# A change to a kernel

A Trainium2 kernel in Tile for eight cores. Each change is traced through the code before it is run; then its result is given, and at the end why.

## The inputs

From the reference program:

~~~python
kernel_name = 'mk_seq_postln_d1_jaxref_r4_cfb98f'
_drawn_inputs = setup_float32
def setup_float32(seed: int=0):
    np.random.seed(seed)
    _w = jnp.asarray
    def _L0_attn_setup():
        import jax, jax.numpy as jnp
        import numpy as np
        B, T, C = (8, 512, 256)
        key = jax.random.key(0)
        ks = jax.random.split(key, 5)
        s_in = 1.0 / np.sqrt(C)
        s3 = 1.0 / np.sqrt(3 * C)
        return {'x': jax.random.normal(ks[0], (B, T, C), dtype=jnp.float32), 'w_attn': jax.random.normal(ks[1], (C, 3 * C), dtype=jnp.float32) * s_in, 'b_attn': jnp.zeros((3 * C,), dtype=jnp.float32), 'w_proj': jax.random.normal(ks[2], (C, C), dtype=jnp.float32) * s_in, 'b_proj': jnp.zeros((C,), dtype=jnp.float32)}
    _L0_attn_in = _L0_attn_setup()
    def _L0_ffn_setup():
        import jax, jax.numpy as jnp
        import numpy as np
        CAPACITY_RATIO = 0.75
        key = jax.random.key(0)
        k1, k2, k3 = jax.random.split(key, 3)
        B, L, D = (4, 2048, 256)
        x = jax.random.normal(k1, (B, L, D), dtype=jnp.float32)
        w_router = jax.random.normal(k2, (D,), dtype=jnp.float32) * 0.02
        w_block = jax.random.normal(k3, (D, D), dtype=jnp.float32) * 0.02
        return {'x': x, 'w_router': w_router, 'w_block': w_block}
    _L0_ffn_in = _L0_ffn_setup()
    _d = {'L0_attn_x': _L0_attn_in['x'], 'L0_attn_w_attn': _L0_attn_in['w_attn'], 'L0_attn_b_attn': _L0_attn_in['b_attn'], 'L0_attn_w_proj': _L0_attn_in['w_proj'], 'L0_attn_b_proj': _L0_attn_in['b_proj'], 'L0_ffn_w_router': _L0_ffn_in['w_router'], 'L0_ffn_w_block': _L0_ffn_in['w_block']}
    _x0 = _d['L0_attn_x']
    _d['L0_attn_x'] = jax.random.normal(jax.random.fold_in(jax.random.key(0), 1), (2, 4096, 256), dtype=_x0.dtype)
    del _x0
    return _d
def setup_float32(seed=0):
    import zlib
    import numpy as np
    out = dict(_drawn_inputs(seed))
    spreads = {'L0_attn_b_attn': (0.0, 0.1), 'L0_attn_b_proj': (0.0, 0.1)}
    factors = {}
    for name, (base, spread) in spreads.items():
        noise = np.random.default_rng([zlib.crc32(name.encode()), seed]).standard_normal(out[name].shape)
        drawn = base * np.exp(spread * noise) if base else spread * noise
        out[name] = jnp.asarray(drawn.astype(out[name].dtype))
    for name, factor in factors.items():
        out[name] = (out[name] * factor).astype(out[name].dtype)
    return out
def setup_inputs():
    return {k: jnp.asarray(v).astype(jnp.bfloat16) for k, v in setup_float32(0).items()}
~~~

## The kernel

This version passes the check below. Lines that stand in the diff are not repeated here, as marked.

~~~python
from concourse import mybir, bass
import concourse.tile as tile
from concourse.libnrt import PhysicalAddress, logical_to_physical_core_id
from concourse.kernels.custom_comms.operand import get_peer_info
F32 = mybir.dt.float32
BF = mybir.dt.bfloat16
I32 = mybir.dt.int32
A = mybir.AluOpType
AF = mybir.ActivationFunctionType
ET = mybir.EngineType
AX = mybir.AxisListType
GROUPS = [list(range(8))]
KSEL = 3072
EPS = 1e-5
VW = 260
GC = 0.044715
GK = 0.7978845608028654
SAFE = 55.0
def input_shard_spec():
    return {}
def _phys(arm, r):
    p = logical_to_physical_core_id(arm.logical - arm.logical % 8 + r, arm.node_id_4, trn_type="TRN2")
    return PhysicalAddress.from_phys(p, node_id=arm.node_id_4) if isinstance(p, int) else p
def kernel(tc, ins, outs):
    nc = tc.nc
    x = ins["L0_attn_x"]
    out = outs[0]
    w_attn, b_attn = ins["L0_attn_w_attn"], ins["L0_attn_b_attn"]
    w_proj, b_proj = ins["L0_attn_w_proj"], ins["L0_attn_b_proj"]
# ... lines 30 to 36 stand in the diff
            tc.psum_pool(name="psM", bufs=1) as psM, \
            tc.manual_schedule():
        pid = nc.sync.partition_id()
        wqk_in = cp.tile([128, 2, 512], BF, name="wqk_in")
        wv_in = cp.tile([128, 2, 256], BF, name="wv_in")
        wp = cp.tile([128, 2, 256], BF, name="wp")
        wblk = cp.tile([128, 2, 256], BF, name="wblk")
        bq = cp.tile([128, 2], BF, name="bq")
        bv = cp.tile([128, 2], BF, name="bv")
        bp = cp.tile([1, 256], BF, name="bp")
        wr = cp.tile([1, 256], BF, name="wr")
        xc = [cp.tile([128, 4, 256], BF, name=f"xc{b}") for b in range(2)]
        xo = [cp.tile([128, 4, 256], BF, name=f"xo{b}") for b in range(2)]
        wa3 = w_attn.rearrange("(h p) n -> p h n", p=128)
        xc_view = [x[b].rearrange("(g r p) c -> r p g c", g=4, r=8, p=128) for b in range(2)]
        xo_view = [x[b].rearrange("(g p r) c -> r p g c", g=4, p=128, r=8) for b in range(2)]
        def ld(t, view):
            nc.sync.dma_start(out=t[:], in_=view[bass.ds(pid, 1)].rearrange("r p g c -> p (r g) c"))
        S.dma_start(out=wqk_in[:], in_=wa3[:, :, 0:512])
        ld(xc[0], xc_view[0])
        ld(xo[0], xo_view[0])
        S.dma_start(out=wv_in[:], in_=wa3[:, :, 512:768])
        nc.sync.dma_start(out=wp[:], in_=w_proj.rearrange("(h p) n -> p h n", p=128))
        ld(xc[1], xc_view[1])
        S.dma_start(out=bq[:], in_=b_attn[0:256].rearrange("(h p) -> p h", p=128))
        ld(xo[1], xo_view[1])
        nc.sync.dma_start(out=bv[:], in_=b_attn[512:768].rearrange("(h p) -> p h", p=128))
        nc.sync.dma_start(out=bp[:], in_=b_proj.rearrange("(o n) -> o n", o=1))
        nc.sync.dma_start(out=wr[:], in_=w_r.rearrange("(o n) -> o n", o=1))
        nc.sync.dma_start(out=wblk[:], in_=w_b.rearrange("(h p) n -> p h n", p=128))
        onesb = cp.tile([128, 128], BF, name="onesb")
        V.memset(onesb[:], 1.0)
        ident = cp.tile([128, 128], BF, name="ident")
        G.affine_select(ident[:], onesb[:], [[-1, 128]], A.is_equal, 0.0, base=0, channel_multiplier=1)
        ones32 = cp.tile([128, 128], F32, name="ones32")
        V.memset(ones32[:], 1.0)
        halfb = cp.tile([128, 1], BF, name="halfb")
        V.memset(halfb[:], 0.5)
        pidv = V.partition_id()
        rtab = cp.tile([128, 8], F32, name="rtab")
        G.iota(rtab[:], [[1, 8]], base=0, channel_multiplier=0, allow_small_or_imprecise_dtypes=True)
        rcol = cp.tile([128, 1], F32, name="rcol")
        V.tensor_copy(rcol[:], rtab[:, bass.ds(pidv, 1)])
        ident32 = cp.tile([128, 128], F32, name="ident32")
        G.affine_select(ident32[:], ones32[:], [[-1, 128]], A.is_equal, 0.0, base=0, channel_multiplier=1)
# ... lines 82 to 90 stand in the diff
        GT = [cp.tile([128, 2, 512], BF, name=f"GT{b}") for b in range(2)]
# ... lines 92 to 310 stand in the diff
        ffn_done = [0, 0]
        for b in range(2):
            G.memset(cnt[b][:], 0.0)
        npb = [0]
        def emit_S(grp):
            b, g, kind, gp = grp
            ps = psS.tile([128, 8, 128], F32, name="s")
            q0 = g * 128
# ... lines 319 to 346 stand in the diff
            if kind == "A":
                if part == 1:
# ... lines 349 to 367 stand in the diff
            V.scalar_tensor_tensor(h_[:], av[:, 0:256], rD[:, 0:1], xb[b][:, g, :], A.mult, A.add)
# ... lines 369 to 386 stand in the diff
            G.tensor_scalar(r2[:], rp[:, 0:1], 2.0, None, A.mult)
            yield
            x1b = wk.tile([128, 256], BF, name="x1b")
            S.activation(x1b[:], h_[:], AF.Identity, bias=nb[:, 0:1], scale=rp[:, 0:1])
            dg = wk.tile([128, 128], F32, name="dg")
            V.tensor_scalar(dg[:], ident32[:], sc[b][e][:, ei:ei + 1], None, A.mult)
            G.tensor_scalar(yu[b][g][:], h_[:], rp[:, 1:2], nb[:, 1:2], A.mult, A.add)
            yield
            pr = psM.tile([128, 128], F32, name="m")
            T.matmul(pr[:], ones32[:], dg[:], start=True, stop=True)
            S.copy(row[b][:, g * 128:(g + 1) * 128], pr[:])
            yield
            pt = psM.tile([128, 2, 128], BF, name="m")
            for h in range(2):
                T.transpose(pt[:, h, :], x1b[:, h * 128:(h + 1) * 128], ident[:])
            x1T = wk.tile([128, 2, 128], BF, name="x1T")
            V.tensor_copy(x1T[:], pt[:])
            yield
            u = psM.tile([128, 256], F32, name="u")
            for h in range(2):
                T.matmul(u[:], x1T[:, h, :], wblk[:, h, :], start=h == 0, stop=h == 1)
            sq = wk.tile([128, 256], F32, name="sq")
            S.activation(sq[:], u[:], AF.Square)
            V.scalar_tensor_tensor(sq[:], sq[:], 1.0 / GC, u[:], A.add, A.mult)
            yield
            th = sq
            S.activation(th[:], sq[:], AF.Tanh, scale=GK * GC)
            yield
            V.scalar_tensor_tensor(th[:], th[:], 1.0, u[:], A.add, A.mult)
            z = wk.tile([128, 256], F32, name="z")
            V.scalar_tensor_tensor(z[:], h_[:], r2[:, 0:1], th[:], A.mult, A.add)
            bs2 = wk.tile([128, 6], F32, name="bs2")
            mv2 = wk.tile([128, 2], F32, name="mv2")
            V.bn_stats(bs2[:], z[:])
            V.bn_aggr(mv2[:], bs2[:])
            rz = wk.tile([128, 1], F32, name="rz")
            nz = wk.tile([128, 1], F32, name="nz")
            G.tensor_scalar(rz[:], mv2[:, 1:2], 4.0 * EPS, None, A.add)
            G.tensor_tensor(rz[:], rz[:], mhalf[:, 0:1], A.pow)
            G.tensor_scalar(nz[:], rz[:], mv2[:, 0:1], -1.0, A.mult, A.mult)
            yield
            ys = z
# ... lines 429 to 486 stand in the diff
                cc.wait_inc(cc.sems[0], inc, acquire=[sx[b][e][:]])
# ... lines 488 to 496 stand in the diff
        def finish(b):
            for n in range(4):
                V.tensor_scalar(sel[b][:, n:n + 1], cnt[b][:, n:n + 1], KSEL - 0.25 - nhalf[b][n], None, A.is_lt)
            ov = out[b].rearrange("(g p r) c -> g p r c", g=4, p=128)
            with tc.collective(replica_groups=GROUPS, shared_outs=[t[:] for t in rb[b]], sems=4, stream=f"send{b}") as cc:
                for g in range(4):
                    V.scalar_tensor_tensor(rb[b][g][:, 0, :], dz[b][g][:], sel[b][:, g:g + 1], yu[b][g][:], A.mult, A.add)
                for arm in tc.SwitchCoreId([ET.Pool, ET.SP]):
                    me = arm.logical % 8
                    root = _phys(arm, 0)
                    if me:
                        p = get_peer_info(arm.pa, root)
                        for g in range(4):
                            cc.remote_dma(rb[b][g][:, me], rb[b][g][:, 0], remote_sem=cc.sems[g], pid=p.peer_pid,
                                          routing_id=p.peer_routing_id, dma_engine_mask=p.peer_dma_mask)
                    else:
                        n = sum(bin(get_peer_info(_phys(arm, r), root).peer_dma_mask).count("1") for r in range(1, 8))
                        cc.wait_entry_barrier(synchronizes=[t[:] for t in rb[b]])
                        for g in range(4):
                            cc.wait_inc(cc.sems[g], n, acquire=[rb[b][g][:]])
                            nc.sync.dma_start(out=ov[g], in_=rb[b][g][:])
            yield
        def advance():
            for gen in list(gens):
                try:
                    next(gen)
                except StopIteration:
                    gens.remove(gen)
        groups = []
        for b in range(2):
            for g in range(4):
                groups += [(b, g, "A", g), (b, g, "B", g)] + [(b, g, "F", gp) for gp in range(g)]
        pend = None
        def run_AV(pend, last):
            pg, pP = pend
            emit_AV(pg, pP, 0, last)
            if pg[2] == "F":
                advance()
            emit_AV(pg, pP, 1, last)
# ... lines 536 to 546 stand in the diff
            advance()
~~~

## The check

Each version is built for the chip and then run in the instruction-level simulator with its race detector on. The run must end, and the outputs must be finite and agree with the reference within bounds. A version can fail by a data race, a semaphore race, a deadlock, NaN or inf, wrong values, a read of memory that it has not written, or a refusal by the build. The simulator fills memory that was never written with NaN and refuses most reads of bytes that still belong to an earlier tile. Tile gives a tile its slot at its first write; tiles of one tag take their slots in the order in which the code first writes them, while other ready work may be reordered; a deadlock over slots is found when the kernel is built.

## Change 1, to the kernel above

~~~diff
--- before.py
+++ after.py
@@ -30,7 +30,7 @@
     w_r, w_b = ins["L0_ffn_w_router"], ins["L0_ffn_w_block"]
     V, S, G, T = nc.vector, nc.scalar, nc.gpsimd, nc.tensor
     with tc.sbuf_pool(name="const", bufs=1) as cp, \
-            tc.sbuf_pool(name="pp", bufs=3) as pp, \
+            tc.sbuf_pool(name="pp", bufs=3) as pp, tc.sbuf_pool(name="cmp", bufs=4) as cmp_, \
             tc.sbuf_pool(name="wk", bufs=2) as wk, tc.sbuf_pool(name="w1", bufs=1) as w1, \
             tc.psum_pool(name="psS", bufs=2) as psS, \
             tc.psum_pool(name="psA", bufs=2) as psA, \
@@ -82,9 +82,15 @@
         mhalf = cp.tile([128, 2], F32, name="mhalf")
         V.memset(mhalf[:], -0.5)
         PB = [cp.tile([128, 4, 128], BF, name=f"PB{i}") for i in range(2)]
-        xTx = [[cp.tile([128, 8, 256], BF, name=f"xTx{b}{g}") for g in range(4)] for b in range(2)]
-        Vx = [[cp.tile([128, 8, VW], BF, name=f"Vx{b}{g}") for g in range(4)] for b in range(2)]
-        nmall = cp.tile([128, 8, 2], F32, name="nmall")
+        mio = w1.tile([128, 4, 64], F32, name="big2")
+        G.iota(mio[:], [[-128, 4], [8, 64]], base=0, channel_multiplier=-1, allow_small_or_imprecise_dtypes=True)
+        riota = cp.tile([128, 128], F32, name="riota")
+        G.iota(riota[:], [[1, 128]], base=0, channel_multiplier=-8, allow_small_or_imprecise_dtypes=True)
+        gtab = cp.tile([128, 4], F32, name="gtab")
+        G.iota(gtab[:], [[1024, 4]], base=0, channel_multiplier=0, allow_small_or_imprecise_dtypes=True)
+        XT = [cp.tile([128, 4, 8, 256], BF, name=f"XT{b}") for b in range(2)]
+        VX = [cp.tile([128, 4, 8, VW], BF, name=f"VX{b}") for b in range(2)]
+        nmall = [cp.tile([128, 8, 1], F32, name=f"nmall{b}") for b in range(2)]
         vo = [cp.tile([128, 4, VW], BF, name=f"vo{b}") for b in range(2)]
         xcT = [cp.tile([128, 4, 2, 128], BF, name=f"xcT{b}") for b in range(2)]
         xoT = [cp.tile([128, 2, 512], BF, name=f"xoT{b}") for b in range(2)]
@@ -92,219 +98,252 @@
         xb = [cp.tile([128, 4, 256], F32, name=f"xb{b}") for b in range(2)]
         xn2 = cp.tile([128, 2, 4], F32, name="xn2")
         nm = cp.tile([128, 2], F32, name="nm")
-        ALL = [t[:] for b in range(2) for t in xTx[b] + Vx[b]] + [nmall[:]]
-        with tc.collective(replica_groups=GROUPS, shared_outs=ALL, sems=17) as cc:
-            sem_of = {}
-            incs = []
-            def bcast(k, dst, src):
-                inc = cc.remote_dma_broadcast_einops(dst[:], src, remote_sem=cc.sems[k], repeat="R p f -> S p R f")
-                incs.append((k, inc, dst))
+        def xT(b, g, j, h):
+            return XT[b][:, g, j, h * 128:(h + 1) * 128]
+        slots = {"m": psM, "u": psM, "s": psS, "av": psA}
+        def pt_(tag, shape, dt):
+            return slots[tag].tile(shape, dt, name=tag)
+        def evac(eng, o, i):
+            V.tensor_copy(o, i) if eng == "v" else S.copy(o, i)
+        def transp_c(b, gp, tag, eng):
+            ps = pt_(tag, [128, 2, 2, 128], BF)
+            for k in range(2):
+                for h in range(2):
+                    T.transpose(ps[:, k, h, :], xc[b][:, 2 * gp + k, h * 128:(h + 1) * 128], ident[:])
+            evac(eng, xcT[b][:, 2 * gp:2 * gp + 2], ps[:])
+        def transp_o(b, h, tag, eng):
+            ps = pt_(tag, [128, 512], BF)
+            for g in range(4):
+                T.transpose(ps[:, g * 128:(g + 1) * 128], xo[b][:, g, h * 128:(h + 1) * 128], ident[:])
+            evac(eng, xoT[b][:, h, :], ps[:])
+        def make_G(b, ch, tag, eng):
+            ps = pt_(tag, [128, 512], F32)
+            for h in range(2):
+                T.matmul(ps[:], wqk[:, h, ch * 128:(ch + 1) * 128], xoT[b][:, h, :], start=h == 0, stop=h == 1)
+            if eng == "v":
+                V.tensor_scalar(GT[b][:, ch, :], ps[:], gb[:, ch:ch + 1], None, A.add)
+            else:
+                S.activation(GT[b][:, ch, :], ps[:], AF.Identity, bias=gb[:, ch:ch + 1])
+        def make_V(b, g, tag, eng):
+            ps = pt_(tag, [128, 256], F32)
+            for h in range(2):
+                T.matmul(ps[:], xcT[b][:, g, h, :], wvp[:, h, :], start=h == 0, stop=h == 1)
+            evac(eng, vo[b][:, g, 0:256], ps[:])
+        def norms(b, engs):
+            for g in range(4):
+                if engs[g] == "v":
+                    junk = wk.tile([128, 256], BF, name="junk")
+                    V.scalar_tensor_tensor(junk[:], xc[b][:, g, :], 1.0, xc[b][:, g, :], A.mult, A.mult, accum_out=xn2[:, b, g:g + 1])
+                else:
+                    junk = wk.tile([128, 256], F32, name="sq")
+                    S.activation(junk[:], xc[b][:, g, :], AF.Square, accum_out=xn2[:, b, g:g + 1])
+            V.tensor_reduce(nm[:, b:b + 1], xn2[:, b, :], axis=AX.X, op=A.max)
+        def bcast(cc, k, dst, src):
+            inc = cc.remote_dma_broadcast_einops(dst, src, remote_sem=cc.sems[k], repeat="R p f -> S p R f")
+            return (k, inc, dst)
+        def send_xT(cc, k, b, g):
+            return bcast(cc, k, XT[b][:, g], xcT[b][:, g, :, :].rearrange("p h n -> p (h n)"))
+        def send_V(cc, k, b, g):
+            return bcast(cc, k, VX[b][:, g], vo[b][:, g, :])
+        def transpose_w(src, col0, tag, eng, name):
+            t = pp.tile([128, 2, 256], BF, name="P")
+            ps = pt_(tag, [128, 2, 256], BF)
+            for dh in range(2):
+                for ch in range(2):
+                    T.transpose(ps[:, dh, ch * 128:(ch + 1) * 128], src[:, ch, col0 + dh * 128: col0 + dh * 128 + 128], ident[:])
+            evac(eng, t[:], ps[:])
+            return t
+        def wprod(o, lT, r_, ch, tag, eng):
+            ps = pt_(tag, [128, 256], F32)
+            for dh in range(2):
+                T.matmul(ps[:], lT[:, dh, ch * 128:(ch + 1) * 128], r_[:, dh, :], start=dh == 0, stop=dh == 1)
+            evac(eng, o[:, ch, :], ps[:])
+        ALL = [XT[0][:], VX[0][:], XT[1][:, 0], VX[1][:, 0], nmall[0][:], nmall[1][:]]
+        mask = cp.tile([128, 4, 64], BF, name="mask")
+        with tc.collective(replica_groups=GROUPS, shared_outs=ALL, sems=9) as cc:
             warm = psM.tile([128, 512], F32, name="m")
-            for _ in range(14):
+            for _ in range(26):
                 T.matmul(warm[:, 0:128], onesb[:], onesb[:], start=True, stop=True)
             V.memset(vo[0][:, :, 256:VW], 1.0)
             V.memset(vo[1][:, :, 256:VW], 1.0)
-            def transp_c(b):
-                ps = psS.tile([128, 4, 2, 128], BF, name="s")
-                for g in range(4):
-                    for h in range(2):
-                        T.transpose(ps[:, g, h, :], xc[b][:, g, h * 128:(h + 1) * 128], ident[:])
-                V.tensor_copy(xcT[b][:, 0:2], ps[:, 0:2])
-                S.copy(xcT[b][:, 2:4], ps[:, 2:4])
-            def send_xT(b, g):
-                bcast(8 * b + g, xTx[b][g], xcT[b][:, g, :, :].rearrange("p h n -> p (h n)"))
-            def send_V(b, g):
-                bcast(8 * b + 4 + g, Vx[b][g], vo[b][:, g, :])
-            def norms(b):
-                for g in range(4):
-                    if g < 2:
-                        junk = wk.tile([128, 256], F32, name="junk")
-                        V.scalar_tensor_tensor(junk[:], xc[b][:, g, :], 1.0, xc[b][:, g, :], A.mult, A.mult, accum_out=xn2[:, b, g:g + 1])
-                    else:
-                        junk = wk.tile([128, 256], F32, name="sq")
-                        S.activation(junk[:], xc[b][:, g, :], AF.Square, accum_out=xn2[:, b, g:g + 1])
-            def transpose_w(src, col0, eng, tag):
-                t = cp.tile([128, 2, 256], BF, name=tag)
-                ps = psM.tile([128, 2, 256], BF, name="m" if eng == "v" else "u")
-                for dh in range(2):
-                    for ch in range(2):
-                        T.transpose(ps[:, dh, ch * 128:(ch + 1) * 128], src[:, ch, col0 + dh * 128: col0 + dh * 128 + 128], ident[:])
-                if eng == "v":
-                    V.tensor_copy(t[:], ps[:])
-                else:
-                    S.copy(t[:], ps[:])
-                return t
-            def transp_o(b):
-                ps = psS.tile([128, 2, 512], BF, name="s")
-                for h in range(2):
-                    for g in range(4):
-                        T.transpose(ps[:, h, g * 128:(g + 1) * 128], xo[b][:, g, h * 128:(h + 1) * 128], ident[:])
-                V.tensor_copy(xoT[b][:, 0, :], ps[:, 0, :])
-                S.copy(xoT[b][:, 1, :], ps[:, 1, :])
-            def make_G(b):
-                ps = psS.tile([128, 2, 512], F32, name="s")
-                for ch in range(2):
-                    for h in range(2):
-                        T.matmul(ps[:, ch, :], wqk[:, h, ch * 128:(ch + 1) * 128], xoT[b][:, h, :], start=h == 0, stop=h == 1)
-                V.tensor_scalar(GT[b][:, 0, :], ps[:, 0, :], gb[:, 0:1], None, A.add)
-                S.activation(GT[b][:, 1, :], ps[:, 1, :], AF.Identity, bias=gb[:, 1:2])
-            def make_V(b):
-                ps = psS.tile([128, 4, 256], F32, name="s")
-                for g in range(4):
-                    for h in range(2):
-                        T.matmul(ps[:, g, :], xcT[b][:, g, h, :], wvp[:, h, :], start=h == 0, stop=h == 1)
-                V.tensor_copy(vo[b][:, 0:2, 0:256], ps[:, 0:2])
-                S.copy(vo[b][:, 2:4, 0:256], ps[:, 2:4])
-            transp_c(0)
-            send_xT(0, 0)
-            send_xT(0, 1)
-            wqT = transpose_w(wqk_in, 0, "v", "wqT")
-            wkT = transpose_w(wqk_in, 256, "s", "wkT")
+            V.tensor_scalar(mask[:], mio[:], rcol[:, 0:1], 0.0, A.add, A.is_lt)
+            V.tensor_scalar(mask[:], mask[:], -30000.0, None, A.mult)
+            norms(0, "vvss")
+            wqT = transpose_w(wqk_in, 0, "m", "v", "wqT")
+            wkT = transpose_w(wqk_in, 256, "u", "s", "wkT")
+            transp_c(0, 0, "av", "v")
+            transp_c(0, 1, "av", "s")
+            incs = [bcast(cc, 8, nmall[0][:], nm[:, 0:1])]
+            incs.append(send_xT(cc, 0, 0, 0))
+            incs.append(send_xT(cc, 1, 0, 1))
             wqk = cp.tile([128, 2, 256], BF, name="wqk")
-            ps = psM.tile([128, 2, 256], F32, name="m")
-            for ch in range(2):
-                for dh in range(2):
-                    T.matmul(ps[:, ch, :], wqT[:, dh, ch * 128:(ch + 1) * 128], wkT[:, dh, :], start=dh == 0, stop=dh == 1)
-            V.tensor_copy(wqk[:, 0, :], ps[:, 0, :])
-            S.copy(wqk[:, 1, :], ps[:, 1, :])
+            wprod(wqk, wqT, wkT, 0, "m", "v")
+            wprod(wqk, wqT, wkT, 1, "u", "s")
+            wvT = transpose_w(wv_in, 0, "s", "v", "wvT")
             gb = cp.tile([128, 2], F32, name="gb")
-            ps = psM.tile([128, 2], F32, name="u")
+            ps = psS.tile([128, 2], F32, name="s")
             for ch in range(2):
                 for dh in range(2):
                     T.matmul(ps[:, ch:ch + 1], wkT[:, dh, ch * 128:(ch + 1) * 128], bq[:, dh:dh + 1], start=dh == 0, stop=dh == 1)
             V.tensor_copy(gb[:], ps[:])
-            transp_o(0)
-            wvT = transpose_w(wv_in, 0, "v", "wvT")
+            transp_o(0, 0, "av", "v")
+            transp_o(0, 1, "av", "s")
             wvp = cp.tile([128, 2, 256], BF, name="wvp")
-            ps = psM.tile([128, 2, 256], F32, name="u")
-            for ch in range(2):
-                for dh in range(2):
-                    T.matmul(ps[:, ch, :], wvT[:, dh, ch * 128:(ch + 1) * 128], wp[:, dh, :], start=dh == 0, stop=dh == 1)
-            V.tensor_copy(wvp[:, 0, :], ps[:, 0, :])
-            S.copy(wvp[:, 1, :], ps[:, 1, :])
-            make_G(0)
-            make_V(0)
-            send_V(0, 0)
-            send_xT(0, 2)
-            send_V(0, 1)
-            send_xT(0, 3)
-            send_V(0, 2)
-            send_V(0, 3)
-            norms(0)
-            norms(1)
-            V.tensor_reduce(nm[:], xn2[:], axis=AX.X, op=A.max)
-            incs.append((16, cc.remote_dma_broadcast_einops(nmall[:], nm[:], remote_sem=cc.sems[16], repeat="R p f -> S p R f"), nmall))
-            transp_c(1)
-            transp_o(1)
-            make_G(1)
-            make_V(1)
-            for g in range(4):
-                send_xT(1, g)
-                send_V(1, g)
-            for k, inc, dst in incs:
-                cc.wait_inc(cc.sems[k], inc, acquire=[dst[:]])
-        mio = w1.tile([128, 4, 64], F32, name="big2")
-        G.iota(mio[:], [[-128, 4], [8, 64]], base=0, channel_multiplier=-1, allow_small_or_imprecise_dtypes=True)
-        mask = cp.tile([128, 4, 64], BF, name="mask")
-        V.tensor_scalar(mask[:], mio[:], rcol[:, 0:1], 0.0, A.add, A.is_ge)
-        riota = cp.tile([128, 128], F32, name="riota")
-        G.iota(riota[:], [[1, 128]], base=0, channel_multiplier=-8, allow_small_or_imprecise_dtypes=True)
+            wprod(wvp, wvT, wp, 0, "m", "v")
+            wprod(wvp, wvT, wp, 1, "u", "s")
+            make_G(0, 0, "s", "v")
+            make_G(0, 1, "s", "s")
+            make_V(0, 0, "av", "v")
+            make_V(0, 1, "av", "s")
+            incs.append(send_V(cc, 4, 0, 0))
+            incs.append(send_V(cc, 5, 0, 1))
+            gm = cp.tile([1, 2], F32, name="gm")
+            def g_norm(b):
+                gsq = w1.tile([128, 2, 512], BF, name="big2")
+                V.tensor_tensor(gsq[:], GT[b][:], GT[b][:], A.mult)
+                ps = psM.tile([1, 512], F32, name="m")
+                for h in range(2):
+                    T.matmul(ps[:], onesb[:, 0:1], gsq[:, h, :], start=h == 0, stop=h == 1)
+                V.tensor_reduce(gm[:, b:b + 1], ps[:], axis=AX.X, op=A.max)
+            flags = [cp.tile([1, 1], I32, name=f"flag{b}") for b in range(2)]
+            def x_norm(b):
+                nx = wk.tile([128, 1], F32, name="nx")
+                V.tensor_reduce(nx[:], nmall[b][:, :, 0], axis=AX.X, op=A.max)
+                ps = psM.tile([1, 128], F32, name="u")
+                T.matmul(ps[:], nx[:], ident32[:], start=True, stop=True)
+                xm = wk.tile([1, 1], F32, name="xm")
+                V.tensor_reduce(xm[:], ps[:], axis=AX.X, op=A.max)
+                V.tensor_tensor(xm[:], xm[:], gm[:, b:b + 1], A.mult)
+                V.tensor_scalar(flags[b][:], xm[:], (SAFE * 16.0) ** 2, None, A.is_gt)
+            cc.wait_inc(cc.sems[8], incs[0][1], acquire=[nmall[0][:]])
+            g_norm(0)
+            make_V(0, 2, "av", "s")
+            make_V(0, 3, "av", "s")
+            incs.append(send_xT(cc, 2, 0, 2))
+            incs.append(send_V(cc, 6, 0, 2))
+            incs.append(send_xT(cc, 3, 0, 3))
+            incs.append(send_V(cc, 7, 0, 3))
+            x_norm(0)
+            for k, inc, dst in incs[1:]:
+                cc.wait_inc(cc.sems[k], inc, acquire=[dst])
         for t in PB:
             G.memset(t[:], 0.0)
-        ps = psM.tile([1, 256], F32, name="m")
-        for dh in range(2):
-            T.matmul(ps[:], bv[:, dh:dh + 1], wp[:, dh, :], start=dh == 0, stop=dh == 1)
-        bias1 = cp.tile([1, 256], F32, name="bias1")
-        V.tensor_tensor(bias1[:], ps[:], bp[:], A.add)
-        ps = psM.tile([128, 256], F32, name="u")
-        T.matmul(ps[:], ones32[0:1, :], bias1[:], start=True, stop=True)
         biasB = cp.tile([128, 256], F32, name="biasB")
-        S.copy(biasB[:], ps[:])
-        wsum = cp.tile([1, 1], F32, name="wsum")
-        wrc = cp.tile([1, 256], F32, name="wrc")
-        V.tensor_reduce(wsum[:], wr[:], axis=AX.X, op=A.add)
-        V.tensor_scalar(wsum[:], wsum[:], 1.0 / 256.0, None, A.mult)
-        V.tensor_scalar(wrc[:], wr[:], wsum[:, 0:1], None, A.subtract)
-        ps = psM.tile([128, 256], F32, name="m")
-        T.matmul(ps[:], ones32[0:1, :], wrc[:], start=True, stop=True)
         wrB = cp.tile([128, 256], F32, name="wrB")
-        S.copy(wrB[:], ps[:])
-        for b in range(2):
-            for g in range(4):
-                G.tensor_tensor(xb[b][:, g, :], xo[b][:, g, :], biasB[:], A.add)
-        gm = cp.tile([1, 2], F32, name="gm")
-        for b in range(2):
-            gsq = w1.tile([128, 2, 512], BF, name="big2")
-            V.tensor_tensor(gsq[:], GT[b][:], GT[b][:], A.mult)
-            ps = psM.tile([1, 512], F32, name="m")
-            for h in range(2):
-                T.matmul(ps[:], onesb[:, 0:1], gsq[:, h, :], start=h == 0, stop=h == 1)
-            V.tensor_reduce(gm[:, b:b + 1], ps[:], axis=AX.X, op=A.max)
-        nx = cp.tile([128, 2], F32, name="nx")
-        V.tensor_reduce(nx[:], nmall[:].rearrange("p r b -> p b r"), axis=AX.X, op=A.max)
-        ps = psM.tile([1, 2, 128], F32, name="u")
-        for b in range(2):
-            T.matmul(ps[:, b, :], nx[:, b:b + 1], ident32[:], start=True, stop=True)
-        xm = cp.tile([1, 2], F32, name="xm")
-        V.tensor_reduce(xm[:], ps[:], axis=AX.X, op=A.max)
-        V.tensor_tensor(xm[:], xm[:], gm[:], A.mult)
-        xm1 = cp.tile([1, 1], F32, name="xm1")
-        V.tensor_reduce(xm1[:], xm[:], axis=AX.X, op=A.max)
-        flag = cp.tile([1, 1], I32, name="flag")
-        V.tensor_scalar(flag[:], xm1[:], (SAFE * 16.0) ** 2, None, A.is_gt)
+        def rows():
+            ps = psM.tile([1, 256], F32, name="m")
+            for dh in range(2):
+                T.matmul(ps[:], bv[:, dh:dh + 1], wp[:, dh, :], start=dh == 0, stop=dh == 1)
+            bias1 = cp.tile([1, 256], F32, name="bias1")
+            V.tensor_tensor(bias1[:], ps[:], bp[:], A.add)
+            wsum = cp.tile([1, 1], F32, name="wsum")
+            wrc = cp.tile([1, 256], F32, name="wrc")
+            V.tensor_reduce(wsum[:], wr[:], axis=AX.X, op=A.add)
+            V.tensor_scalar(wsum[:], wsum[:], 1.0 / 256.0, None, A.mult)
+            V.tensor_scalar(wrc[:], wr[:], wsum[:, 0:1], None, A.subtract)
+            ps = psM.tile([128, 256], F32, name="u")
+            T.matmul(ps[:], ones32[0:1, :], bias1[:], start=True, stop=True)
+            S.copy(biasB[:], ps[:])
+            ps = psM.tile([128, 256], F32, name="m")
+            T.matmul(ps[:], ones32[0:1, :], wrc[:], start=True, stop=True)
+            S.copy(wrB[:], ps[:])
+            for b in range(2):
+                for g in range(4):
+                    G.tensor_tensor(xb[b][:, g, :], xo[b][:, g, :], biasB[:], A.add)
+        rows()
         def slow(b):
-            am = w1.tile([128, 8, 128], F32, name="big1")
+            ri3 = w1.tile([128, 8, 128], F32, name="big1")
             for R in range(8):
-                V.tensor_scalar(am[:, R, :], riota[:], rcol[:, 0:1], -128.0 * R, A.subtract, A.is_gt)
-                V.tensor_scalar(am[:, R, :], am[:, R, :], -1e30, None, A.mult)
-            def scores(g, gp):
-                ps = psS.tile([128, 8, 128], F32, name="s")
-                for hf in range(2):
-                    for h in range(2):
-                        T.matmul(ps[:, 4 * hf:4 * hf + 4, :], GT[b][:, h, g * 128:(g + 1) * 128],
-                                 xTx[b][gp][:, 4 * hf:4 * hf + 4, h * 128:(h + 1) * 128], start=h == 0, stop=h == 1)
-                if gp < g:
-                    return ps
-                sm = w1.tile([128, 8, 128], F32, name="big2")
-                V.tensor_tensor(sm[:], ps[:], am[:], A.add)
-                return sm
-            for g in range(4):
-                mx = wk.tile([128, 4], F32, name="mx")
-                for gp in range(g + 1):
-                    V.tensor_reduce(mx[:, gp:gp + 1], scores(g, gp)[:], axis=AX.XY, op=A.max)
-                nmx = wk.tile([128, 1], F32, name="nmx")
-                V.tensor_reduce(nmx[:], mx[:, 0:g + 1], axis=AX.X, op=A.max)
-                V.tensor_scalar(nmx[:], nmx[:], -1.0 / 16.0, None, A.mult)
-                av = psA.tile([128, 512], F32, name="av")
-                for gp in range(g + 1):
-                    sc_ = scores(g, gp)
+                V.tensor_scalar(ri3[:, R, :], riota[:], 128.0 * R, None, A.add)
+            with tc.For_i(0, 4) as g:
+                mo = wk.tile([128, 1], F32, name="mo")
+                acc = w1.tile([128, 257], F32, name="acc")
+                V.memset(mo[:], -1e30)
+                V.memset(acc[:], 0.0)
+                with tc.For_i(0, 4) as gp:
+                    thr = wk.tile([128, 1], F32, name="thr")
+                    V.tensor_tensor(thr[:], gtab[:, bass.ds(g, 1)], gtab[:, bass.ds(gp, 1)], A.subtract)
+                    V.tensor_tensor(thr[:], thr[:], rcol[:], A.add)
+                    am = w1.tile([128, 8, 128], F32, name="big2")
+                    V.tensor_scalar(am[:], ri3[:], thr[:, 0:1], -1e30, A.is_gt, A.mult)
+                    ps = psS.tile([128, 8, 128], F32, name="s")
+                    for hf in range(2):
+                        for h in range(2):
+                            T.matmul(ps[:, 4 * hf:4 * hf + 4, :], GT[b][:, h, bass.ds(g * 128, 128)],
+                                     XT[b][:, bass.ds(gp, 1), 4 * hf:4 * hf + 4, h * 128:(h + 1) * 128].rearrange("p o r n -> p (o r) n"),
+                                     start=h == 0, stop=h == 1)
+                    V.tensor_tensor(am[:], ps[:], am[:], A.add)
+                    mn = wk.tile([128, 1], F32, name="mn")
+                    V.tensor_reduce(mn[:], am[:], axis=AX.XY, op=A.max)
+                    V.tensor_tensor(mn[:], mn[:], mo[:], A.max)
+                    nmx = wk.tile([128, 1], F32, name="nmx")
+                    V.tensor_scalar(nmx[:], mn[:], -1.0 / 16.0, None, A.mult)
+                    al = wk.tile([128, 1], F32, name="al")
+                    S.activation(al[:], mo[:], AF.Exp, bias=nmx[:, 0:1], scale=1.0 / 16.0)
+                    V.tensor_copy(mo[:], mn[:])
                     Pr = pp.tile([128, 8, 128], BF, name="P")
-                    S.activation(Pr[:], sc_[:], AF.Exp, bias=nmx[:, 0:1], scale=1.0 / 16.0)
+                    S.activation(Pr[:], am[:], AF.Exp, bias=nmx[:, 0:1], scale=1.0 / 16.0)
                     pt = psM.tile([128, 8, 128], BF, name="m")
                     for R in range(8):
                         T.transpose(pt[:, R, :], Pr[:, R, :], ident[:])
                     Pk = pp.tile([128, 8, 128], BF, name="P")
                     V.tensor_copy(Pk[:], pt[:])
+                    av = psA.tile([128, 512], F32, name="av")
                     for R in range(8):
-                        T.matmul(av[:, 0:257], Pk[:, R, :], Vx[b][gp][:, R, 0:257], start=gp == 0 and R == 0,
-                                 stop=gp == g and R == 7, skip_group_check=True)
-                rD = wk.tile([128, 1], F32, name="rDs")
-                V.reciprocal(rD[:], av[:, 256:257])
-                V.scalar_tensor_tensor(xb[b][:, g, :], av[:, 0:256], rD[:, 0:1], xb[b][:, g, :], A.mult, A.add)
+                        T.matmul(av[:, 0:257], Pk[:, R, :], VX[b][:, bass.ds(gp, 1), R, 0:257].rearrange("p o n -> p (o n)"),
+                                 start=R == 0, stop=R == 7, skip_group_check=True)
+                    V.scalar_tensor_tensor(acc[:], acc[:], al[:, 0:1], av[:, 0:257], A.mult, A.add)
+                rs_ = wk.tile([128, 1], F32, name="rDs")
+                V.reciprocal(rs_[:], acc[:, 256:257])
+                xbg = xb[b][:, bass.ds(g, 1), :].rearrange("p o n -> p (o n)")
+                V.scalar_tensor_tensor(xbg, acc[:, 0:256], rs_[:, 0:1], xbg, A.mult, A.add)
             V.memset(GT[b][:], 0.0)
+            V.memset(VX[b][:].rearrange("p g r n -> p (g r) n")[:, :, 0:256], 0.0)
+        def guard(b):
+            fv = nc.values_load(flags[b][0:1, 0:1], min_val=0, max_val=1)
+            with tc.If(fv > 0):
+                slow(b)
+        def prep1():
+            norms(1, "vvss")
+            transp_c(1, 0, "m", "v")
+            yield
+            transp_c(1, 1, "u", "s")
+            transp_o(1, 0, "m", "v")
+            yield
+            transp_o(1, 1, "u", "s")
+            yield
+            make_G(1, 0, "m", "v")
+            make_G(1, 1, "u", "s")
+            yield
+            make_V(1, 0, "m", "v")
+            make_V(1, 1, "u", "s")
+            yield
+            make_V(1, 2, "m", "v")
+            make_V(1, 3, "u", "s")
+            yield
+            g_norm(1)
+            yield
             for g in range(4):
-                V.memset(Vx[b][g][:, :, 0:256], 0.0)
-        fv = nc.values_load(flag[0:1, 0:1], min_val=0, max_val=1, engines=[ET.PE, ET.Activation, ET.DVE])
-        with tc.If(fv > 0):
-            slow(0)
-            slow(1)
+                while g and group_no[0] < 5 + 2 * g:
+                    yield
+                outs_ = [XT[1][:, g], VX[1][:, g]] + ([nmall[1][:]] if g == 0 else [])
+                with tc.collective(replica_groups=GROUPS, shared_outs=outs_, sems=3) as cc:
+                    inc = [send_xT(cc, 0, 1, g), send_V(cc, 1, 1, g)]
+                    if g == 0:
+                        inc.append(bcast(cc, 2, nmall[1][:], nm[:, 1:2]))
+                    for k, n_, dst in inc:
+                        cc.wait_inc(cc.sems[k], n_, acquire=[dst])
+                yield
+            x_norm(1)
+        group_no = [0]
         rb = [[cp.tile([128, 8, 256], BF, name=f"rb{b}{g}") for g in range(4)] for b in range(2)]
         hh = [[cp.tile([128, 256], F32, name=f"hh{b}{g}") for g in range(4)] for b in range(2)]
         yu = [[cp.tile([128, 256], F32, name=f"yu{b}{g}") for g in range(4)] for b in range(2)]
         dz = hh
         row = [cp.tile([128, 512], F32, name=f"row{b}") for b in range(2)]
-        sc = [[cp.tile([128, 2], F32, name=f"sc{b}0"), cp.tile([128, 1], F32, name=f"sc{b}1"), cp.tile([128, 1], F32, name=f"sc{b}2")] for b in range(2)]
-        sx = [[cp.tile([128, 8, 2], F32, name=f"sx{b}0"), cp.tile([128, 8, 1], F32, name=f"sx{b}1"), cp.tile([128, 8, 1], F32, name=f"sx{b}2")] for b in range(2)]
+        NSET = [(4,), (3, 1)]
+        sc = [[cp.tile([128, n], F32, name=f"sc{b}{k}") for k, n in enumerate(NSET[b])] for b in range(2)]
+        sx = [[cp.tile([128, 8, n], F32, name=f"sx{b}{k}") for k, n in enumerate(NSET[b])] for b in range(2)]
         cnt = [cp.tile([128, 4], F32, name=f"cnt{b}") for b in range(2)]
         sel = [cp.tile([128, 4], F32, name=f"sel{b}") for b in range(2)]
         nact = [0, 0]
@@ -319,28 +358,25 @@
             if kind == "F":
                 for j in range(8):
                     for h in range(2):
-                        T.matmul(ps[:, j, :], xTx[b][gp][:, j, h * 128:(h + 1) * 128], GT[b][:, h, q0:q0 + 128], start=h == 0, stop=h == 1)
+                        T.matmul(ps[:, j, :], xT(b, gp, j, h), GT[b][:, h, q0:q0 + 128], start=h == 0, stop=h == 1)
                 P = pp.tile([128, 8, 128], BF, name="P")
                 S.activation(P[:], ps[:], AF.Exp, scale=1.0 / 16.0)
             elif kind == "A":
                 for j in range(4):
                     for h in range(2):
-                        T.matmul(ps[:, j, :], xTx[b][g][:, j, h * 128:(h + 1) * 128], GT[b][:, h, q0:q0 + 128], start=h == 0, stop=h == 1)
+                        T.matmul(ps[:, j, :], xT(b, g, j, h), GT[b][:, h, q0:q0 + 128], start=h == 0 and j == 0, stop=False, skip_group_check=True)
+                T.matmul(ps[:, 0:4, 0:64], ident[:], mask[:], start=False, stop=True, skip_group_check=True)
                 P = pp.tile([128, 4, 128], BF, name="PA")
                 S.activation(P[:], ps[:, 0:4, :], AF.Exp, scale=1.0 / 16.0)
             else:
                 for j in range(4):
                     for h in range(2):
-                        T.matmul(ps[:, j, 0:64], xTx[b][g][:, 4 + j, h * 128:(h + 1) * 128], GT[b][:, h, q0 + 64:q0 + 128], start=h == 0, stop=h == 1)
+                        T.matmul(ps[:, j, 0:64], xT(b, g, 4 + j, h), GT[b][:, h, q0 + 64:q0 + 128], start=h == 0 and j == 0, stop=False, skip_group_check=True)
+                T.matmul(ps[:, 0:4, 0:64], ident[:], mask[:], start=False, stop=True, skip_group_check=True)
                 P = PB[npb[0] % 2]
                 npb[0] += 1
                 S.activation(P[:, :, 64:128], ps[:, 0:4, 0:64], AF.Exp, scale=1.0 / 16.0)
             return P
-        def emit_mask(grp, P):
-            if grp[2] == "A":
-                V.tensor_tensor(P[:, :, 0:64], P[:, :, 0:64], mask[:], A.mult)
-            elif grp[2] == "B":
-                V.tensor_tensor(P[:, :, 64:128], P[:, :, 64:128], mask[:], A.mult)
         avt = {}
         def emit_AV(grp, P, part, last):
             b, g, kind, gp = grp
@@ -349,19 +385,19 @@
                     return
                 avt[b, g] = psA.tile([128, 512], F32, name="av")
                 for j in range(4):
-                    T.matmul(avt[b, g][:, 0:257], P[:, j, :], Vx[b][g][:, j, 0:257], start=j == 0, stop=False, skip_group_check=True)
+                    T.matmul(avt[b, g][:, 0:257], P[:, j, :], VX[b][:, g, j, 0:257], start=j == 0, stop=False, skip_group_check=True)
             elif kind == "B":
                 if part == 1:
                     return
                 for j in range(4):
-                    T.matmul(avt[b, g][:, 0:257], P[:, j, :], Vx[b][g][:, 4 + j, 0:257], start=False, stop=last and j == 3, skip_group_check=True)
+                    T.matmul(avt[b, g][:, 0:257], P[:, j, :], VX[b][:, g, 4 + j, 0:257], start=False, stop=last and j == 3, skip_group_check=True)
             else:
                 for j in range(4 * part, 4 * part + 4):
-                    T.matmul(avt[b, g][:, 0:257], P[:, j, :], Vx[b][gp][:, j, 0:257], start=False, stop=last and j == 7, skip_group_check=True)
+                    T.matmul(avt[b, g][:, 0:257], P[:, j, :], VX[b][:, gp, j, 0:257], start=False, stop=last and j == 7, skip_group_check=True)
         gens = []
         def post(b, g):
             av = avt[b, g]
-            e, ei = (0, g) if g < 2 else (g - 1, 0)
+            e, ei = (1, 0) if (b, g) == (1, 3) else (0, g)
             rD = wk.tile([128, 1], F32, name="rD")
             V.reciprocal(rD[:], av[:, 256:257])
             h_ = hh[b][g]
@@ -369,18 +405,18 @@
             bs = wk.tile([128, 6], F32, name="bs")
             mv = wk.tile([128, 2], F32, name="mv")
             V.bn_stats(bs[:], h_[:])
+            junk = wk.tile([128, 256], BF, name="junk")
+            dot = wk.tile([128, 1], F32, name="dot")
+            V.scalar_tensor_tensor(junk[:], h_[:], 1.0, wrB[:], A.mult, A.mult, accum_out=dot[:])
             V.bn_aggr(mv[:], bs[:])
             vv = wk.tile([128, 2], F32, name="vv")
             V.tensor_scalar(vv[:, 0:1], mv[:, 1:2], EPS, None, A.add)
             V.tensor_scalar(vv[:, 1:2], mv[:, 1:2], (4.0 + EPS) / 4.0, EPS * EPS / 4.0, A.mult, A.add)
-            junk = wk.tile([128, 256], F32, name="junk")
-            dot = wk.tile([128, 1], F32, name="dot")
-            V.scalar_tensor_tensor(junk[:], h_[:], 1.0, wrB[:], A.mult, A.mult, accum_out=dot[:])
             rp = wk.tile([128, 2], F32, name="rp")
             nb = wk.tile([128, 2], F32, name="nb")
             G.tensor_tensor(rp[:], vv[:], mhalf[:], A.pow)
             G.tensor_tensor(sc[b][e][:, ei:ei + 1], dot[:], rp[:, 0:1], A.mult)
-            if g >= 1:
+            if ei == NSET[b][e] - 1:
                 gens.append(exch(b, e))
             G.tensor_scalar(nb[:], rp[:], mv[:, 0:1], -1.0, A.mult, A.mult)
             r2 = wk.tile([128, 1], F32, name="r2")
@@ -429,58 +465,42 @@
             S.activation(ys[:], z[:], AF.Identity, bias=nz[:, 0:1], scale=rz[:, 0:1])
             G.tensor_tensor(dz[b][g][:], ys[:], yu[b][g][:], A.subtract)
             ffn_done[b] += 1
-        def col(b, R, g):
-            return sx[b][0][:, R, g:g + 1] if g < 2 else sx[b][g - 1][:, R, 0:1]
-        def count(b, cms, lo, hi):
-            n0, n1 = lo // 128, hi // 128
+        def count(b, cms):
             pc = psM.tile([128, 4], F32, name="m")
+            n0, n1 = min(c[2] for c in cms), max(c[3] for c in cms)
             for n in range(n0, n1):
-                for i, (cm, w) in enumerate(cms):
-                    T.matmul(pc[:, n:n + 1], cm[:, (n - n0) * 128:(n - n0 + 1) * 128], w[:, 0:1], start=i == 0, stop=i == len(cms) - 1)
+                mine = [c for c in cms if c[2] <= n < c[3]]
+                for i, (cm, w, lo, hi) in enumerate(mine):
+                    T.matmul(pc[:, n:n + 1], cm[:, (n - lo) * 128:(n - lo + 1) * 128], w[:, 0:1], start=i == 0, stop=i == len(mine) - 1)
             V.tensor_tensor(cnt[b][:, n0:n1], cnt[b][:, n0:n1], pc[:, n0:n1], A.add)
-        def cmp_old(b, e):
-            g = e + 1
-            for k in range(e):
-                n = 2 if k == 0 else 1
-                cm = w1.tile([128, 8 * n, 128], BF, name=f"big{n}")
-                sxf = sx[b][k][:].rearrange("p r n -> p (r n)")
-                eng = V
-                eng.tensor_tensor(cm[:], row[b][:, g * 128:(g + 1) * 128].unsqueeze(1).to_broadcast([128, 8 * n, 128]),
-                                  sxf.unsqueeze(2).to_broadcast([128, 8 * n, 128]), A.is_lt)
-                yield
-                count(b, [(cm[:, i, :], onesb) for i in range(8 * n)], g * 128, (g + 1) * 128)
-        def cmp_new(b, e, per):
-            gs = (0, 1) if e == 0 else (e + 1,)
-            hi = 128 * (e + 2)
-            cols = [col(b, R, g) for g in gs for R in range(8)]
-            pend = None
+        nhalf = [[0.0] * 4, [0.0] * 4]
+        def compare(b, cols, lo, hi, per):
+            pend = [None, None]
             i = 0
-            while cols or pend:
+            w = (hi - lo) * 128
+            cols = list(cols)
+            while cols or any(pend):
                 nxt = []
+                done = pend.pop(0)
+                if done:
+                    count(b, done)
                 for eng in per[i % len(per)]:
                     if not cols:
                         break
-                    s = cols.pop()
-                    cm = pp.tile([128, 512], BF, name="cm" + eng)
-                    if eng == "v":
-                        V.tensor_scalar(cm[:, 0:hi], row[b][:, 0:hi], s, None, A.is_lt)
-                        nxt.append((cm, onesb))
-                    elif eng == "g":
-                        G.tensor_scalar(cm[:, 0:hi], row[b][:, 0:hi], s, None, A.is_lt)
-                        nxt.append((cm, onesb))
+                    s = cols.pop(0)
+                    cm = cmp_.tile([128, 512], BF, name="cm" + eng)
+                    src = row[b][:, lo * 128:hi * 128]
+                    if eng == "s":
+                        S.activation(cm[:, 0:w], src, AF.Sign, bias=s, scale=-1.0)
+                        nxt.append((cm, halfb, lo, hi))
+                        for n in range(lo, hi):
+                            nhalf[b][n] += 64.0
                     else:
-                        S.activation(cm[:, 0:hi], row[b][:, 0:hi], AF.Sign, bias=s, scale=-1.0)
-                        nxt.append((cm, halfb))
-                        for n in range(hi // 128):
-                            nhalf[b][n] += 64.0
-                if pend:
-                    count(b, pend, 0, hi)
-                pend = nxt
+                        (V if eng == "v" else G).tensor_scalar(cm[:, 0:w], src, s, None, A.is_lt)
+                        nxt.append((cm, onesb, lo, hi))
+                pend.append(nxt)
                 i += 1
                 yield
-        nhalf = [[0.0] * 4, [0.0] * 4]
-        old_done = {}
-        new_done = {}
         def exch(b, e):
             with tc.collective(replica_groups=GROUPS, shared_outs=[sx[b][e][:]], sems=1) as cc:
                 inc = cc.remote_dma_broadcast_einops(sx[b][e][:], sc[b][e][:], remote_sem=cc.sems[0], repeat="R p f -> S p R f")
@@ -488,9 +508,16 @@
             yield
             yield
             yield
-            yield from cmp_old(b, e)
-            yield from cmp_new(b, e, [["v", "g", "v"], ["v", "s", "v"]])
-            if e == 2:
+            def cols(k):
+                return [sx[b][k][:, R, n:n + 1] for n in range(NSET[b][k]) for R in range(8)]
+            if b == 0:
+                yield from compare(0, cols(0), 0, 4, ["vvs", "vvg"])
+            elif e == 0:
+                yield from compare(1, cols(0), 0, 3, ["vvs", "vvg"])
+            else:
+                yield from compare(1, cols(0), 3, 4, ["vvs"])
+                yield from compare(1, cols(1), 0, 4, ["vvs"])
+            if e == len(NSET[b]) - 1:
                 while ffn_done[b] < 4:
                     yield
                 yield from finish(b)
@@ -536,11 +563,16 @@
             if last:
                 gens.append(post(pg[0], pg[1]))
             advance()
-        for grp in groups:
+        gens.append(prep1())
+        for k, grp in enumerate(groups):
+            group_no[0] = k
+            if k == 0:
+                guard(0)
+            elif grp == (1, 0, "A", 0):
+                guard(1)
             P = emit_S(grp)
             if pend is not None:
                 run_AV(pend, grp[:2] != pend[0][:2])
-            emit_mask(grp, P)
             pend = (grp, P)
         run_AV(pend, True)
         while gens:
~~~

### Trace

1. Hunks in order.
   - Pools: `cmp_` is added with 4 bufs.
   - Constants: `mio` (w1 `big2`), `riota` and `gtab` are made early. `XT[b]`, `VX[b]` replace the per-group tiles, and `nmall` is split per batch.
   - Setup: helpers take a PSUM tag; one collective has `sems=9`; the mask becomes additive. `rows`, a looped `slow`, `guard(b)` and generator `prep1` are new.
   - `NSET`, `sc`, `sx` are regrouped.
   - `emit_S`: the mask is added by matmul and `emit_mask` goes. `emit_AV` is re-indexed.
   - `post`: new `e, ei`; `junk` is BF.
   - `count`, `compare`, `exch`: rewritten with a two-deep pipeline on tags `cmv`, `cms`, `cmg`.
   - Main loop: `prep1`, `group_no`, guards.

2. Space. The old and new totals are both near the limit.
   - Const pool: loads 14400; through `mhalf` 16064; `PB` 18112; `riota`, `gtab` 18656; `XT` 51424; `VX` 84704; `nmall`, `vo` 88928; `xcT`, `xoT`, `GT` 101216; `xb` 109408; through `mask` 109984; `wqk`, `gb`, `wvp` 112064; through `wrB` 114208; `bias1`, `wsum`, `wrc` 116288; `rb` 149056; `hh`, `yu` 165440; `row` 169536; small ones 170016.
   - `pp` adds 9216 (179232), `cmp_` 12288 (191520), `wk` about 9472 (200992), `w1` 4096+4096+1056 (210240).
   - The Trainium skill's SBUF page gives about 208 KiB usable, 212992 bytes. It fits, narrowly. The cuts to `wqT`, `wkT`, `wvT` and `junk` pay for the growth.

3. PSUM. `s` takes 2×2 banks, `av` 2, `m` and `u` 1 each: 8 banks. Under `m`, `u` and `av` the largest tiles are [128,512] F32 and [128,8,128] BF, one bank each. No growth.

4. Mask sign and shape. `mio` is -128j + 8q - p. Adding `rcol` and `A.is_lt` 0 marks keys 128j+p later than query 8q+r; times -30000 that is a large negative. `ident` as stationary passes `mask` unchanged onto `ps[:, 0:4, 0:64]`. For B, both sides shift by 512, so the same table serves. After the 1/16 scale, exp is 0. Correct.

5. Does `start=h == 0 and j == 0` corrupt j=1..3? Columns 0:4 of `ps` are 512 fp32, exactly one bank. The first matmul clears that bank's bits. The PSUM page says a later matmul without the flag overwrites where the bit is clear and adds where it is set. So j=1,h=0 overwrites, h=1 adds, and the mask adds last. In A, columns 64:128 also belong to the j matmuls and are written before the exp. In B only 0:64 is read. Closed.

6. First collective. xT uses sems 0–3, V 4–7, the norm 8, which matches `sems=9`. Sem 8 is waited by `cc.wait_inc(cc.sems[8], incs[0][1]` and the rest by `incs[1:]`; each is waited once. Its sends precede that wait on every core, so the mid-block wait cannot starve. `vo` columns 256: are set before `send_V`. `nm[:, 0:1]` is written by `norms(0)`. `wvT` is the third `P` of three slots, and `wkT` is last read for `gb`. Sources precede uses.

7. Does `prep1` finish before `guard(1)` at k=14? Number advances a1, a2, ...; F groups give two. k=1..4 give a1–a4: segments 1–4. k=5 (F) gives a5,a6: `make_V` pairs. k=6: `g_norm(1)`. k=7: collective g=0. k=8: g=1 (8≥7), then a wait since 8<9. k=9: g=2, then a wait. k=10: wait. k=11: g=3 (11≥11). k=12: `x_norm(1)` at a15. So `flags[1]`, `GT[1]`, `XT[1]`, `VX[1]` are written in time.

8. Tag `u` has one slot, and `post` holds its `u` across two yields (segments 5 to 7). Does `prep1` write another `u` inside that span? `post(0,0)` starts at a2 and holds `u` a6–a8; `post(0,1)` starts a6, a10–a12; `post(0,2)` starts a12, a16–a18. `prep1` uses `u` at a2–a6 and a15. At a6 `prep1` stands first in `gens`, so its `evac` precedes the allocation by `post`. a15 lies between a12 and a16. No cycle.

9. `cmv` has 4 slots. One `compare` counts the batch two steps old before creating two more, so at most 4 are live. Do two comparisons overlap? Let advance 0 be the first of `post(0,3)`. `exch(0,0)` runs its collective at 1, yields to 3, and compares at 4–16 (32 columns, 11 creating steps, last count at 16). `post(1,2)` falls at 12, so `exch(1,0)` compares from 16, after the older generator's last count. It creates at 16–23, and its counts end at 25. `post(1,3)` falls at 20, so `exch(1,1)` compares from 24. At 24: two old `v` tiles remain after the older count, plus two new: 4. At 25 the older counts its last batch, then two more are created: 4. At 26 counting comes first. The limit is met exactly, never passed. `cms` and `cmg` hold fewer.

10. Counts. b=0: 32 columns against rows 0:4. b=1: 24 columns on rows 0:3, the same 24 on row 3, then 8 on all four. Each token is compared with 4096 scores. `nhalf` adds 64 for each Sign column, and `exch(1,0)` ends at 25, before `finish(1)`. A self tie under Sign adds 0.5; rank 3071 gives 3071.5 < 3071.75, still right. `row` blocks are written two advances after each `post` starts, compares four after. `pc` columns n0:n1 are the ones read. Closed.

11. `post` indexing: (1,3) maps to set 1 column 0, others to set 0 column g. Exchange starts at ei 3, 2 and 0, when the set is full. `junk` is BF, but `dot` and `xn2`, the accumulators, remain F32. The Trainium skill does not say how VectorE treats a narrow elementwise output beside its accumulator; with FP32 compute inside, the sum should stay fp32.

12. `guard`: `values_load` now has no engine list, which suits loops that involve every engine. At k=14, `slow` needs two `P` slots (one held by the pending group), one `av` (one held by the unfinished (0,3)), and `m`; all exist, and `u` is not used there. Its threshold 1024(g-gp)+r matches `riota`+128R. For gp beyond g the running maximum from gp=0 makes the weight 0. The flag needs a product above 774400; squared norms of a few hundred each stay below, so the branch is not expected to run.

13. Later collectives in `prep1` use sems 0, 1 and, for g=0, 2; each is waited in the same block with no yield inside. Their destinations have no earlier reader. Every core emits them in the same order.

14. Weighing: no fault was met. The riskiest accesses are the `cmv` slots in overlapping comparisons, closed by counting `done` before new tiles, and `u` in `x_norm(1)`, closed by the a15 gap. Residual doubt lies with narrow SBUF room, the builder's view of the loops inside `If`, and the BF `junk`. The forecast is a pass.

Verdict before the run: it passes the check (chance of passing: 77 in 100).

### Result

The version passed the check.

## Why change 1 passed

A near version deadlocked:

~~~text
concourse.bass_interp.DeadlockException: Deadlock detected!
Tile m_4512 (needed by I-4513, InstMatmult from kernel.py::474) is waiting for a slot of tag 'm' (without tag= or offset=, a tile's tag is its name) of pool 'psM' (bufs=1); all of that tag's slots are held by m_4464.
Tile cmv_4462 (needed by I-4463, InstTensorScalarPtr from kernel.py::496) is waiting for a slot of tag 'cmv' (without tag= or offset=, a tile's tag is its name) of pool 'cmp' (bufs=4); all of that tag's slots are held by cmv_4452, cmv_4454, cmv_4456, cmv_4460.
If the tiles on a line above must be live at the same time, raise bufs= for their tag or give some of them another tag.
[cut]
~~~

From that version to this one:

~~~diff
--- before.py
+++ after.py
@@ -365,5 +365,5 @@
                 for j in range(4):
                     for h in range(2):
-                        T.matmul(ps[:, j, :], xT(b, g, j, h), GT[b][:, h, q0:q0 + 128], start=h == 0, stop=h == 1)
+                        T.matmul(ps[:, j, :], xT(b, g, j, h), GT[b][:, h, q0:q0 + 128], start=h == 0 and j == 0, stop=False, skip_group_check=True)
                 T.matmul(ps[:, 0:4, 0:64], ident[:], mask[:], start=False, stop=True, skip_group_check=True)
                 P = pp.tile([128, 4, 128], BF, name="PA")
@@ -372,5 +372,5 @@
                 for j in range(4):
                     for h in range(2):
-                        T.matmul(ps[:, j, 0:64], xT(b, g, 4 + j, h), GT[b][:, h, q0 + 64:q0 + 128], start=h == 0, stop=h == 1)
+                        T.matmul(ps[:, j, 0:64], xT(b, g, 4 + j, h), GT[b][:, h, q0 + 64:q0 + 128], start=h == 0 and j == 0, stop=False, skip_group_check=True)
                 T.matmul(ps[:, 0:4, 0:64], ident[:], mask[:], start=False, stop=True, skip_group_check=True)
                 P = PB[npb[0] % 2]
@@ -482,4 +482,7 @@
             while cols or any(pend):
                 nxt = []
+                done = pend.pop(0)
+                if done:
+                    count(b, done)
                 for eng in per[i % len(per)]:
                     if not cols:
@@ -496,7 +499,4 @@
                         (V if eng == "v" else G).tensor_scalar(cm[:, 0:w], src, s, None, A.is_lt)
                         nxt.append((cm, onesb, lo, hi))
-                done = pend.pop(0)
-                if done:
-                    count(b, done)
                 pend.append(nxt)
                 i += 1
@@ -516,6 +516,6 @@
                 yield from compare(1, cols(0), 0, 3, ["vvs", "vvg"])
             else:
-                yield from compare(1, cols(0), 3, 4, ["vvvsvv"])
-                yield from compare(1, cols(1), 0, 4, ["vvvvvsss"])
+                yield from compare(1, cols(0), 3, 4, ["vvs"])
+                yield from compare(1, cols(1), 0, 4, ["vvs"])
             if e == len(NSET[b]) - 1:
                 while ffn_done[b] < 4:
~~~

The easiest place to break is tag `cmv` of pool `cmp`, with four slots. `compare` counts a batch two trips after making it, so a batch's tiles stay held until then. Here every batch is `"vvs"` or `"vvg"`, two `cmv` tiles, and `count(b, done)` stands before the new tiles, so two batches, four tiles, are the most that are live. The overlap of `exch(1,0)` and `exch(1,1)` also stays at four.

The near version's message shows the limit broken inside one batch. The held tiles cmv_4452, cmv_4454, cmv_4456 and cmv_4460, with cmv_4462 waiting, fit `"vvvsvv"`: three v tiles, a gap where the Sign tile falls, then two more. The fifth v tile needs a slot that only the count of its own batch frees, and that count comes two trips later. Likely, that count needs m_4512, while m_4464 keeps the single `m` slot for a VectorE reader queued behind the blocked I-4463; the message does not name that reader.

The rule, from the message and the code: one batch may not hold more tiles than its tag has slots if the batch's reader comes after it and needs, as is likely here, work queued behind the blocked tile. The new pattern alone meets that rule. The near version's `exch(0,0)` and `exch(1,0)` already ran `"vvs"` and `"vvg"` with the later count, and their `cmv` tiles, which come earlier in the tag's order, got their slots. Whether the later count would also do with `"vvs"` in `exch(1,1)` is not run. The first two hunks change accumulation flags in PSUM and have no part in this deadlock. `"vvvvvsss"` also has five v tiles; it was not reached.

On a chip. No chip run of this version is shown, and a pass in the simulator leaves that open.

The trace in hindsight. The forecast was right. Step 9 decided it, counting at most four live `cmv` tiles through the overlap at advances 24 to 26; the recount agrees, and so do the space sum of 210240 bytes and the advance numbers of steps 7 and 8. Step 10 is false in "`exch(1,0)` ends at 25": its last count is at 25, then `compare` yields, and the generator returns at 26. Step 12's norms of "a few hundred" are an estimate. The pass settles the doubts about SBUF room, about the loops inside `If` at build, and, within the check's bounds, about the BF `junk`.

To carry over. When a pipelined loop makes several tiles of one tag per batch and reads them some trips later, count the tiles of that tag in a single batch, then over all batches not yet read including overlapping generators, against its `bufs`.
